# A change to a kernel

A Trainium2 kernel in Tile for eight cores. Each change is traced through the code before it is run; then its result is given, and at the end why.

## The inputs

From the reference program:

~~~python
kernel_name = 'mk_adj_ffn_d1_adj_r2_4711d5'
~~~

The reference program's inputs, by name, type and shape, before any split over the cores:

~~~text
x: bfloat16 [8, 1024, 128]
adj: bfloat16 [8, 1024, 1024]
L0_gnn_W1: bfloat16 [5, 128, 256]
L0_gnn_b1: bfloat16 [5, 256]
L0_gnn_W2: bfloat16 [5, 256, 128]
L0_gnn_b2: bfloat16 [5, 128]
L0_gnn_fusion_w: bfloat16 [5]
L0_ffn_Wr: bfloat16 [128, 8]
L0_ffn_br: bfloat16 [8]
L0_ffn_ln_g: bfloat16 [8, 128]
L0_ffn_ln_b: bfloat16 [8, 128]
L0_ffn_W1: bfloat16 [8, 128, 512]
L0_ffn_b1: bfloat16 [8, 512]
L0_ffn_W2: bfloat16 [8, 512, 128]
L0_ffn_b2: bfloat16 [8, 128]
~~~

## The kernel

This version passes the check below. Parts that the changes do not touch are left out, as marked.

~~~python
import contextlib
import numpy as np
import ml_dtypes
import concourse.bass as bass
import concourse.tile as tile
from concourse import mybir
from concourse.libnrt import (
    PhysicalAddress,
    get_dma_mask_from_physical,
    logical_to_physical_core_id,
)
F32 = mybir.dt.float32
BF = mybir.dt.bfloat16
U32 = mybir.dt.uint32
I32 = mybir.dt.int32
ALU = mybir.AluOpType
ACT = mybir.ActivationFunctionType
AX = mybir.AxisListType
PSUM = bass.MemoryType.PSUM
ENG = mybir.EngineType
GROUPS = [
    list(range(25)),
    [0, 1, 2, 3, 4, 5, 6, 7, 8],
    [0, 9, 10, 11, 12, 13, 14],
    [6, 7, 8, 12, 13, 14],
    [3, 4, 5, 9, 10, 11],
]
EPS = 1e-5
CAP = 64
CAP1 = 64
def input_shard_spec():
    eight = ("core_a", "core_b", "hbm")
    return {"x": (eight, None, None), "adj": (eight, None, None)}
def kernel(tc, ins, outs):
    nc = tc.nc
    v, s, t, g, sp = nc.vector, nc.scalar, nc.tensor, nc.gpsimd, nc.sync
    bf = ml_dtypes.bfloat16
# ... lines 38 to 67 stand in the diff
        tc.tile_pool(name="c", bufs=1) as cp,
        tc.tile_pool(name="w", bufs=2) as wp,
        tc.tile_pool(name="hp", bufs=4) as hp,
        tc.tile_pool(name="ps1", bufs=3, space=PSUM) as ps1,
        tc.tile_pool(name="psy", bufs=3, space=PSUM) as psy,
        tc.tile_pool(name="psm", bufs=2, space=PSUM) as psm,
        contextlib.ExitStack() as stack,
    ):
        stack.enter_context(tc.manual_schedule())
        xt = cp.tile([128, 8, 128], BF, name="xt")
# ... lines 78 to 86 stand in the diff
        rowb = cp.tile([5, 256], BF, name="rowb")
        w1 = cp.tile([128, 8, 512], BF, name="w1")
        w2 = cp.tile([128, 8, 4, 128], BF, name="w2")
        b1r = cp.tile([128, 512], BF, name="b1r")
# ... lines 91 to 113 stand in the diff
        sel = cp.tile([128, 8, 8], BF, name="sel")
        pw = cp.tile([128, 2, 8, 8], BF, name="pw")
        posm, wv = pw[:, 0], pw[:, 1]
        cnt = cp.tile([128, 2], I32, name="cnt")
        colf = cp.tile([128, 8], F32, name="colf")
        colb = cp.tile([128, 10], F32, name="colb")
        wrc = cp.tile([128, 8], F32, name="wrc")
        wrh = cp.tile([128, 2, 8], BF, name="wrh")
        ob = [cp.tile([128, 2, 128], BF, name=f"ob{i}") for i in range(4)]
        ident = cb[:, 0:128]
        tri = cb[:, 128:256]
        cmat = cb[:, 256:384]
        iota8 = fconst[:, 0:8]
        w1d = ins["L0_ffn_W1"].rearrange("e d h -> d e h")
        w2d = ins["L0_ffn_W2"].rearrange("e (p c) d -> p e c d", c=4)
        v.memset(ones[:], 1.0)
        v.memset(wz[:], 0.0)
        v.memset(dum[:], 1.0)
        v.memset(b1r[:], 0.0)
        v.memset(ef[:], 0.0)
# ... lines 134 to 141 stand in the diff
        s.dma_start(out=cb[:], in_=cb_d[:, :])
# ... lines 143 to 149 stand in the diff
        wload(1, 0)
        sp.dma_start(out=io[:].rearrange("p c e -> p (c e)"), in_=io_d[:, :])
        wload(1, 2)
        wload(2, 0)
        wload(1, 4)
        wload(2, 2)
        wload(1, 6)
        wload(2, 4)
        sp.dma_start(out=b2b[:], in_=ins["L0_ffn_b2"][:, :].partition_broadcast(128))
        wload(2, 6)
        sp.dma_start(out=gw1[:], in_=ins["L0_gnn_W1"].rearrange("g d h -> d g h"))
# ... lines 161 to 171 stand in the diff
            pz = psm.tile([128, 256], F32, name="pz", tag="m")
            for _ in range(n):
                t.matmul(pz[:], lhsT=ones[:], rhs=wz[:], start=True, stop=True)
        def full(c):
            return x0[:, c, :] if c < 2 else xt[:, c, :]
        class Route:
            def __init__(self, c0, n):
                self.c0, self.n, self.cs = c0, n, range(c0, c0 + n)
                f = lambda nm, sh, dt=F32: cp.tile([128, n] + sh, dt, name=f"{nm}{c0}")
                self.st, self.mv, self.rr = f("st", [6]), f("mv", [2]), f("rr", [2])
                self.z, self.mx, self.mi = f("z", [8]), f("mx", [8]), f("mi", [8], U32)
                self.oh, self.dl, self.ww = f("oh", [2, 8], BF), f("dl", [1]), f("ww", [2])
                self.wo = f("wo", [2, 8])
                self.xT = cp.tile([128, n, 128], BF, name=f"xT{c0}")
            def stats(self):
                for c in self.cs:
                    v.bn_stats(self.st[:, c - self.c0, :], full(c))
                for c in self.cs:
                    v.bn_aggr(self.mv[:, c - self.c0, :], self.st[:, c - self.c0, :])
                v.tensor_single_scalar(self.rr[:, :, 0], self.mv[:, :, 1], EPS, op=ALU.add)
                v.tensor_scalar(self.rr[:, :, 1], self.mv[:, :, 1], 1.0 + EPS, EPS * EPS, ALU.mult, ALU.add)
            def stats_gen(self):
                for c in self.cs:
                    v.bn_stats(self.st[:, c - self.c0, :], full(c))
                    yield
                for c in self.cs:
                    v.bn_aggr(self.mv[:, c - self.c0, :], self.st[:, c - self.c0, :])
                    yield
                v.tensor_single_scalar(self.rr[:, :, 0], self.mv[:, :, 1], EPS, op=ALU.add)
                yield
                v.tensor_scalar(self.rr[:, :, 1], self.mv[:, :, 1], 1.0 + EPS, EPS * EPS, ALU.mult, ALU.add)
            def root(self):
                s.activation(self.rr[:], self.rr[:], ACT.Sqrt)
            def recip(self):
                v.reciprocal(self.rr[:], self.rr[:])
            def pow_z(self):
                g.tensor_tensor(self.rr[:, :, 0], self.rr[:, :, 0], mhalf[:, 0:self.n], ALU.pow)
            def pow_n(self):
                g.tensor_tensor(self.rr[:, :, 1], self.rr[:, :, 1], mhalf[:, 0:self.n], ALU.pow)
            def pows(self):
                for h in range(2):
                    g.tensor_tensor(self.rr[:, :, h], self.rr[:, :, h], mhalf[:, 0:self.n], ALU.pow)
            def trans(self, eng=s.copy):
                pt = psm.tile([128, self.n, 128], BF, name="pt", tag="m")
# ... lines 216 to 223 stand in the diff
                                 rhs=wrh[:, h, :], start=(h == 0), stop=(h == 1))
            def pick(self, other=lambda: None):
                n, z = self.n, self.z
                v.tensor_tensor(z[:], self.plg[:], self.rr[:, :, 0:1].to_broadcast([128, n, 8]), ALU.mult)
                other()
                v.tensor_tensor(z[:], z[:], brb[:].unsqueeze(1).to_broadcast([128, n, 8]), ALU.add)
                other()
                for i in range(n):
                    v.max(out=self.mx[:, i, :], in_=z[:, i, :])
                other()
                for i in range(n):
                    v.max_index(self.mi[:, i, :], self.mx[:, i, :], z[:, i, :])
                other()
                v.tensor_tensor(self.oh[:], iota8.unsqueeze(1).unsqueeze(1).to_broadcast([128, n, 2, 8]),
                                self.mi[:, :, 0:2].unsqueeze(3).to_broadcast([128, n, 2, 8]), ALU.is_equal)
                other()
# ... lines 240 to 246 stand in the diff
                v.tensor_tensor(posm[:, self.c0:self.c0 + self.n, :], self.pr[:], self.se, ALU.mult)
            def norm(self, cs=None):
                for c in cs or self.cs:
                    i = c - self.c0
                    v.tensor_scalar(xn[:, c, 0:127], full(c)[:, 0:127], self.mv[:, i, 0:1],
                                    self.rr[:, i, 1:2], ALU.subtract, ALU.mult)
            def gap(self):
                v.tensor_tensor(self.dl[:, :, 0], self.mx[:, :, 0], self.mx[:, :, 1], ALU.subtract)
            def sig(self):
                s.activation(self.dl[:], self.dl[:], ACT.Tanh, scale=0.5)
            def weigh(self):
                n = self.n
                g.tensor_scalar(self.ww[:, :, 0], self.dl[:, :, 0], 0.5, 0.5, ALU.mult, ALU.add)
                g.tensor_scalar(self.ww[:, :, 1], self.dl[:, :, 0], -0.5, 0.5, ALU.mult, ALU.add)
                g.tensor_tensor(self.wo[:], self.oh[:], self.ww[:].unsqueeze(3).to_broadcast([128, n, 2, 8]),
                                ALU.mult)
                g.tensor_tensor(wv[:, self.c0:self.c0 + n, :], self.wo[:, :, 0, :], self.wo[:, :, 1, :],
                                ALU.add)
        class Group:
            def __init__(self, gi, pre=""):
                self.gi, self.pre = gi, pre
                one = 1 if pre else 3
                self.xe = wp.tile([128, 8, 2, CAP], BF, name="xe", tag=pre + "xe", bufs=one)
                self.pT = wp.tile([128, 128, 8], BF, name="pT", tag=pre + "pT", bufs=one)
                self.ysb = wp.tile([128, 8, 128], BF, name="ysb", tag=pre + "ysb", bufs=1 if pre else 2)
                self.P, self.Pw, self.h = {}, {}, {}
            def at(self, tile, k):
                if self.pre:
                    return tile[:, bass.ds(self.gi + k, 1), :].rearrange("p o d -> p (o d)")
                return tile[:, self.gi * 2 + k, :]
            def place(self, pos, k):
                P = wp.tile([128, CAP, 8], BF, name="P", tag=self.pre + "P", bufs=2 if self.pre else 6)
                v.tensor_tensor(P[:], io[:], self.at(pos, k).unsqueeze(1).to_broadcast([128, CAP, 8]),
                                ALU.is_equal)
                self.P[k] = P
            def gather(self, k, eng=s.copy):
                pg = psm.tile([128, CAP, 8], F32, name="pg", tag="m")
                t.matmul(pg[:].rearrange("p c e -> p (c e)"), lhsT=self.at(xn, k),
                         rhs=self.P[k][:].rearrange("p c e -> p (c e)"), start=True, stop=True)
                eng(self.xe[:, :, k, :], pg[:].rearrange("p c e -> p e c"))
            def spill(self, q):
                gi = self.gi
                sp.dma_start(out=scr[gi][q].rearrange("k (t e) -> t k e", e=8),
                             in_=pw[:, q, 2 * gi:2 * gi + 2, :])
                if q == 0:
                    self.bc = wp.tile([128, 2, 1024], BF, name="bc", tag="bc")
            def fetch(self, q):
                for k in range(2):
                    sp.dma_start(out=self.bc[k * 64:(k + 1) * 64, q, :],
                                 in_=scr[self.gi][q, k, :].partition_broadcast(64))
# ... lines 297 to 303 stand in the diff
                                self.at(wv, k).unsqueeze(1).to_broadcast([128, CAP, 8]), ALU.mult)
                self.Pw[k] = Pw
            def flip(self):
                ptp = psm.tile([128, 8, 128], BF, name="ptp", tag="m")
                for e in range(8):
                    for k in range(2):
                        t.transpose(ptp[k * 64:(k + 1) * 64, e, :], self.Pw[k][:, :, e], ident)
                v.tensor_copy(self.pT[:].rearrange("p t e -> p e t"), ptp[:])
            def st1(self, e):
                p1 = ps1.tile([128, 4, 128], F32, name="p1")
                for hc in range(4):
                    t.matmul(p1[:, hc, :], lhsT=w1gv[:, e, hc, :],
                             rhs=self.xe[:, e, :, :].rearrange("p k c -> p (k c)"), start=True, stop=True)
                hT = hp.tile([128, 4, 128], BF, name="hT", tag=self.pre + "hT")
                s.activation(hT[:], p1[:], ACT.Gelu)
                self.h[e] = hT
            def st2(self, e, cuts=(0, 4)):
                if e in cuts:
                    self.y = psy.tile([128, 4, 128], F32, name="y", tag="y")
                    self.lo = e
                for hc in range(4):
                    t.matmul(self.y[:, e - self.lo, :], lhsT=self.h[e][:, hc, :], rhs=w2[:, e, hc, :],
                             start=(hc == 0), stop=(hc == 3))
                if e + 1 in cuts or e == 7:
                    v.tensor_tensor(self.ysb[:, self.lo:e + 1, :], self.y[:, 0:e + 1 - self.lo, :],
                                    b2b[:, self.lo:e + 1, :], ALU.add)
            def combine(self, lo=0, hi=8):
                if lo == 0:
                    self.co = [psy.tile([128, 128], F32, name="co", tag="y") for _ in range(2)]
                for e in range(lo, hi):
                    for k in range(2):
                        t.matmul(self.co[k][:], lhsT=self.pT[k * 64:(k + 1) * 64, :, e],
                                 rhs=self.ysb[k * 64:(k + 1) * 64, e, :], start=(e == 0), stop=(e == 7))
            def finish(self):
                for k in range(2):
# ... lines 339 to 345 stand in the diff
            else:
                g.tensor_scalar(mf[:, e, 0:127], cmat[:, 0:127], colf[:, e:e + 1], None, ALU.mult)
# ... lines 348 to 463 stand in the diff
        g3, g2, g1 = Group(3), Group(2), Group(1)
        warm(14)
        r3.stats()
        r3.root()
        r3.recip()
        s.activation(dum[:, 0:1], r3.rr[:, 0, 0:1], ACT.Gelu)
        r3.trans(v.tensor_copy)
        psS = psy.tile([128, 8], F32, name="psS", tag="y")
        t.matmul(psS[:], lhsT=ones[:], rhs=wr[:], start=True, stop=True)
        prow = ps1.tile([128, 16], BF, name="prow", tag="p1")
        t.transpose(prow[:], rows[:], ident[0:16, 0:16])
        v.scalar_tensor_tensor(out=wrc[:], in0=psS[:], scalar=-1.0 / 128, in1=wr[:], op0=ALU.mult, op1=ALU.add)
        v.tensor_copy(colf[:], prow[:, 0:8])
        v.tensor_copy(wrh[:, 0, :], wrc[:])
        v.tensor_copy(mf[:, :, 127], prow[:, 8:16])
        v.tensor_tensor(wrh[:, 1, :], wrc[:], wrh[:, 0, :], ALU.subtract)
        v.tensor_copy(ef[:, :, 127], cb[:, 0:8])
        r3.norm()
        warm(3)
        r3.logits()
        for e in range(4):
            scaled(e)
        it = r12.stats_gen()
        ig = gnn_b()
        skip = lambda i: lambda: next(i, None)
        r3.pick(skip(it))
        warm(6)
        fold(0)
        fold_out(0)
        fold(1)
        fold_out(1)
        r3.rank()
        r12.trans()
        gnn_a()
        scaled(4)
        scaled(5)
        for _ in it:
            pass
        r3.pos()
# ... lines 503 to 523 stand in the diff
            yield
            yield from ig
        ib = between()
        r12.pick(skip(ib))
        r12.gap()
        for _ in ib:
# ... lines 530 to 536 stand in the diff
            r12.rank()
            r12.norm((4,))
            fold_out(5)
            r12.norm((5,))
            r12.pos()
            g2.place(posm, 0)
            g2.place(posm, 1)
            r12.sig()
            r12.weigh()
            gnn_w()
            for q in range(2):
                g2.spill(q)
                g1.spill(q)
            g2.fetch(0)
            g2.fetch(1)
        groups = {3: g3, 2: g2, 1: g1}
        fill = {
# ... lines 554 to 576 stand in the diff
            t.matmul(ptot[:], lhsT=ones[:], rhs=sel[:].rearrange("p c e -> p (c e)"), start=True, stop=True)
            v.tensor_reduce(cnt[:, 0:1], ptot[:], op=ALU.max, axis=AX.X)
        seq = [(gi, e) for gi in (3, 2, 1, 0) for e in range(8)]
        for i, (gi, e) in enumerate(seq[:24]):
            if (gi, e) == (2, 0):
                g0 = groups[0] = Group(0)
            groups[seq[i + 2][0]].st1(seq[i + 2][1])
            groups[gi].st2(e)
            if (gi, e) in fill:
                fill[(gi, e)]()
        big = nc.values_load(cnt[0:1, 0:1], engines=(ENG.PE, ENG.Activation, ENG.DVE, ENG.Pool, ENG.SP),
                             min_val=0, max_val=128)
        with tc.If(big > CAP1, preferred_fallthrough_block=True):
            posf = cp.tile([128, 8, 8], BF, name="posf")
            fb = cp.tile([128, 8, 128], F32, name="fb")
            v.tensor_single_scalar(posf[:], posm, float(-CAP), op=ALU.add)
            with tc.For_i(0, 8, 2) as ci:
                gf = Group(ci, "f")
                for k in range(2):
                    gf.place(posf, k)
                    gf.weight(k)
                for k in range(2):
                    gf.gather(k)
                gf.flip()
                for e in range(8):
                    gf.st1(e)
                    gf.st2(e)
                gf.combine()
                for k in range(2):
                    v.tensor_copy(gf.at(fb, k), gf.co[k][:])
            v.tensor_tensor(x0[:], fb[:, 0:2, :], x0[:], ALU.add)
            v.tensor_tensor(xt[:, 2:4, :], fb[:, 2:4, :], xt[:, 2:4, :], ALU.add)
            for gi in (2, 3):
                v.tensor_tensor(ob[gi][:], fb[:, 2 * gi:2 * gi + 2, :], ob[gi][:], ALU.add)
        for e in range(8):
            if e + 2 < 8:
                g0.st1(e + 2)
            g0.st2(e, (0, 4, 6))
            if e == 0:
                g1.combine()
                g1.finish()
            if e == 2:
                g0.spread()
            if e == 6:
                g0.combine(0, 6)
        g0.combine(6, 8)
        g0.finish()
        for gi in (3, 2, 1, 0):
            s.dma_start(out=out[0].rearrange("(g p k) d -> p g k d", p=128, k=2)[:, gi], in_=ob[gi][:])
        stack.close()
        rcv = cp.tile([128, 8, 4, 2, 128], BF, name="rcv")
        with tc.collective(replica_groups=[list(range(8))], shared_outs=[rcv[:]], sems=4) as cc:
            for arm in tc.SwitchCoreId([ENG.Pool, ENG.SP], n=128):
                r = arm.logical % 8
                node = arm.node_id_4
                root = logical_to_physical_core_id(arm.logical - r, node, trn_type="TRN2")
                me = arm.pa.phys
                if r == 0:
                    cc.wait_entry_barrier(synchronizes=[rcv[:]])
                    tot = 0
                    for q in range(1, 8):
                        o = logical_to_physical_core_id(arm.logical + q, node, trn_type="TRN2")
                        tot += bin(get_dma_mask_from_physical(o, root)).count("1")
                    for gi in (3, 2, 1, 0):
                        cc.wait_inc(cc.sems[gi], tot, acquire=[rcv[:, :, gi]])
                        sp.dma_start(
                            out=out[1:8].rearrange("r (g p k) d -> p g r (k d)", p=128, k=2)[:, gi],
# ... lines 644 to 652 left out
~~~

## The check

Each version is built for the chip and then run in the instruction-level simulator with its race detector on. The run must end, and the outputs must be finite and agree with the reference within bounds. A version can fail by a data race, a semaphore race, a deadlock, NaN or inf, wrong values, a read of memory that it has not written, or a refusal by the build. The simulator fills memory that was never written with NaN and refuses most reads of bytes that still belong to an earlier tile. Tile gives a tile its slot at its first write; tiles of one tag take their slots in the order in which the code first writes them, while other ready work may be reordered; a deadlock over slots is found when the kernel is built. The race detector takes semaphore waits and drains, with what follows from them, as order. Queue order serves between TensorE's matmuls and transposes, except in the row-tile case below; on another engine it does not order a compute instruction's write after an earlier compute instruction's read, whatever the distance. It also counts as data races, when nothing orders them, two engines on one PSUM bank and 32-partition quadrant, reads included; two matmuls from different row tiles of one tiling mode into one bank and quadrant; and two Pool instructions in which different Q7 cores both read or both write the same 16 partitions, the cores being counted from each operand's start partition. A wait on an engine's compute instruction covers its earlier compute instructions. Most reads of SBUF or PSUM bytes last written under another tensor's name are refused, padding included.

## Change 1, to the kernel above

~~~diff
--- before.py
+++ after.py
@@ -38,30 +38,40 @@
     x_in = ins["x"]
     out = outs[0]
     cb_np = np.zeros((128, 384), np.float32)
-    cs_np = np.zeros((25, 256), np.float32)
+    cs_np = np.zeros((128, 256 + 160), np.float32)
     cb_np[:, 0:128] = np.eye(128)
     cb_np[:, 128:256] = np.triu(np.ones((128, 128)))
     cm_ = np.eye(128)
     cm_[127, 0:127] = -1.0
     cb_np[:, 256:384] = cm_
     for n in range(25):
-        cs_np[n, (n % 2) * 128 + n // 2] = 1.0
+        for b in range(4):
+            cs_np[32 * b + n, (n % 2) * 128 + n // 2] = 1.0
+    for gi in range(5):
+        cs_np[gi, 256 + 32 * gi + 25] = 1.0
     cb_d = nc.inline_tensor(cb_np.astype(bf), "k_cb")
     cs_d = nc.inline_tensor(cs_np.astype(bf), "k_cs")
     io_np = np.zeros((128, CAP, 8), np.float32)
     io_np[:, :, :] = (np.arange(CAP) + 1 + CAP1 - CAP)[None, :, None]
     io_d = nc.inline_tensor(io_np.reshape(128, CAP * 8).astype(bf), "k_io")
-    fc = np.zeros((128, 164), np.float32)
-    fc[:, 163] = np.arange(128) % CAP + 1 + CAP1 - CAP
+    fc = np.zeros((128, 96), np.float32)
+    fc[:, 95] = np.arange(128) % CAP + 1 + CAP1 - CAP
     fc[:, 0:8] = np.arange(8)[None, :]
-    cm = np.zeros((25, 5, 25), np.float32)
-    rm = np.zeros((25, 5), np.float32)
+    cm = np.zeros((4, 32, 2, 25), np.float32)
+    eye = np.zeros((4, 32, 25), np.float32)
+    one = np.zeros((4, 32, 2), np.float32)
+    pick = np.zeros((4, 32, 2, 5), np.float32)
     for gi, idx in enumerate(GROUPS):
-        cm[:, gi, idx] = 1.0
-        rm[idx, gi] = 1.0
-    fc[:25, 8:133] = cm.reshape(25, 125)
-    fc[:25, 133:138] = rm
-    fc[:25, 138:163] = np.eye(25)
+        for n in idx:
+            cm[gi % 4, n, gi // 4, idx] = 1.0
+            pick[gi % 4, n, gi // 4, gi] = 1.0
+    for n in range(25):
+        eye[:, n, n] = 1.0
+    one[:, 25, :] = 1.0
+    fc[:, 8:58] = cm.reshape(128, 50)
+    fc[:, 58:83] = eye.reshape(128, 25)
+    fc[:, 83:85] = one.reshape(128, 2)
+    fc[:, 85:95] = pick.reshape(128, 10)
     fc_d = nc.inline_tensor(fc, "k_fc")
     scr = [nc.dram_tensor(f"k_scr{i}", [2, 2, 1024], BF) for i in range(4)]
     with (
@@ -78,9 +88,9 @@
         xv = x_in[0].rearrange("(g p k) d -> p g k d", p=128, k=2)
         xt4 = xt[:].rearrange("p (g k) d -> p g k d", k=2)
         cb = cp.tile([128, 384], BF, name="cb")
-        cs = cp.tile([25, 256], BF, name="cs")
+        cs = cp.tile([128, 416], BF, name="cs")
         io = cp.tile([128, CAP, 8], BF, name="io")
-        fconst = cp.tile([128, 164], F32, name="fconst")
+        fconst = cp.tile([128, 96], F32, name="fconst")
         wr = cp.tile([128, 8], BF, name="wr")
         brb = cp.tile([128, 8], BF, name="brb")
         rows = cp.tile([16, 128], BF, name="rows")
@@ -91,23 +101,29 @@
         b2b = cp.tile([128, 8, 128], BF, name="b2b")
         gw1 = cp.tile([128, 5, 256], BF, name="gw1")
         gw2 = cp.tile([128, 5, 2, 128], BF, name="gw2")
-        s2 = cp.tile([26, 5, 128], BF, name="s2")
-        adjt = cp.tile([25, 25], BF, name="adjt")
-        fwb = cp.tile([32, 5], BF, name="fwb")
-        x25 = cp.tile([25, 128], BF, name="x25")
+        s2 = cp.tile([128, 2, 128], BF, name="s2")
+        b2g = cp.tile([128, 128], BF, name="b2g")
+        adjt = cp.tile([128, 25], BF, name="adjt")
+        fwb = cp.tile([128, 5], BF, name="fwb")
+        x25 = cp.tile([128, 128], BF, name="x25")
         ones = cp.tile([128, 128], BF, name="ones")
         ef = cp.tile([128, 8, 128], BF, name="ef")
-        b1o = cp.tile([128, 4, 512], BF, name="b1o")
+        b1o = cp.tile([128, 2, 512], BF, name="b1o")
         w1g = cp.tile([128, 8, 512], BF, name="w1g")
         w1gv = w1g[:].rearrange("p e (m c) -> p e c m", c=4)
         mf = cp.tile([128, 8, 128], BF, name="mf")
         dum = cp.tile([128, 2], F32, name="dum")
         wz = cp.tile([128, 256], BF, name="wz")
         mhalf = cp.tile([128, 8], F32, name="mhalf")
-        nwp = cp.tile([32, 8], F32, name="nwp")
-        fw32 = cp.tile([32, 5], F32, name="fw32")
-        nwm = cp.tile([25, 5], F32, name="nwm")
-        nt = cp.tile([26, 5, 25], BF, name="nt")
+        nwp = cp.tile([128, 8], F32, name="nwp")
+        fw32 = cp.tile([128, 5], F32, name="fw32")
+        nwm = cp.tile([128, 2], F32, name="nwm")
+        nws = cp.tile([128, 2, 5], F32, name="nws")
+        nwr = cp.tile([128, 2], F32, name="nwr")
+        nt = cp.tile([128, 2, 32], BF, name="nt")
+        an = cp.tile([128, 2, 32], BF, name="an")
+        hgb = cp.tile([128, 10, 32], BF, name="hgb")
+        og = cp.tile([128, 2, 128], BF, name="og")
         xn = cp.tile([128, 8, 128], BF, name="xn")
         x0 = cp.tile([128, 2, 128], F32, name="x0")
         x0b = cp.tile([128, 2, 128], BF, name="x0b")
@@ -134,8 +150,12 @@
         v.memset(xn[:, :, 127:128], 1.0)
         v.memset(mhalf[:], -0.5)
         v.memset(nwp[:], float(np.e))
-        v.memset(nt[:], 1.0)
-        g.memset(b1o[:], 0.0)
+        g.memset(an[:], 0.0)
+        g.memset(an[:, :, 25:26], 1.0)
+        s.memzero(b2g[:])
+        s.memzero(hgb[:])
+        s.memzero(og[:])
+        v.memset(b1o[:], 0.0)
         sp.dma_start(out=xt4[:, 3], in_=xv[:, 3])
         s.dma_start(out=wr[:], in_=ins["L0_ffn_Wr"][:, :])
         sp.dma_start(out=rows[0:8, :], in_=ins["L0_ffn_ln_g"][:, :])
@@ -143,7 +163,7 @@
         sp.dma_start(out=rows[8:16, :], in_=ins["L0_ffn_ln_b"][:, :])
         sp.dma_start(out=xt4[:, 0:3], in_=xv[:, 0:3])
         sp.dma_start(out=b1r[0:8, :], in_=ins["L0_ffn_b1"][:, :])
-        sp.dma_start(out=b1o[127:128], in_=ins["L0_ffn_b1"][1:8:2, :].unsqueeze(0))
+        sp.dma_start(out=b1o[127:128], in_=ins["L0_ffn_b1"][5:8:2, :].unsqueeze(0))
         def wload(which, e):
             dst, src = (w1, w1d) if which == 1 else (w2, w2d)
             sp.dma_start(out=dst[:, e:e + 2], in_=src[:, e:e + 2])
@@ -161,11 +181,13 @@
         sp.dma_start(out=gw2[:], in_=ins["L0_gnn_W2"].rearrange("g (p c) d -> p g c d", c=2))
         g.dma_start(out=fconst[:], in_=fc_d[:, :])
         g.dma_start(out=brb[:], in_=ins["L0_ffn_br"][:].partition_broadcast(128))
-        g.dma_start(out=adjt[:], in_=ins["adj"][0, 0:25, 0:25])
-        g.dma_start(out=fwb[:], in_=ins["L0_gnn_fusion_w"][:].partition_broadcast(32))
-        g.dma_start(out=x25[:], in_=x_in[0, 0:25, :])
+        four = lambda tile: tile[:].rearrange("(b p) m -> b p m", b=4)
+        rep4 = lambda ap: ap.unsqueeze(0).to_broadcast([4] + list(ap.shape))
+        g.dma_start(out=adjt[:], in_=rep4(ins["adj"][0, 0:32, 0:25]))
+        g.dma_start(out=fwb[:], in_=ins["L0_gnn_fusion_w"][:].partition_broadcast(128))
+        g.dma_start(out=x25[:], in_=rep4(x_in[0, 0:32, :]))
         g.dma_start(out=rowb[:], in_=ins["L0_gnn_b1"][:, :])
-        g.dma_start(out=s2[25:26, :, :], in_=ins["L0_gnn_b2"][:, :].unsqueeze(0))
+        g.dma_start(out=b2g[0:5, :], in_=ins["L0_gnn_b2"][:, :])
         g.dma_start(out=cs[:], in_=cs_d[:, :])
         s.activation(dum[:, 0:1], dum[:, 1:2], ACT.Sqrt)
         def warm(n):
@@ -216,8 +238,11 @@
                 for c in self.cs:
                     t.transpose(pt[:, c - self.c0, :], x0b[:, c, :] if c < 2 else xt[:, c, :], ident)
                 eng(self.xT[:], pt[:])
+            def small(self, name):
+                pool, tag = (psm, "m") if self.c0 == 0 else (psy, "y")
+                return pool.tile([128, self.n, 8], F32, name=name, tag=tag)
             def logits(self):
-                self.plg = psm.tile([128, self.n, 8], F32, name="plg", tag="m")
+                self.plg = self.small("plg")
                 for c in self.cs:
                     for h in range(2):
                         t.matmul(self.plg[:, c - self.c0, :], lhsT=self.xT[:, c - self.c0, :],
@@ -240,7 +265,7 @@
                 self.se = sel[:, self.c0:self.c0 + n, :]
                 v.tensor_tensor(self.se, self.oh[:, :, 0, :], self.oh[:, :, 1, :], ALU.add)
             def rank(self):
-                self.pr = psm.tile([128, self.n, 8], F32, name="pr", tag="m")
+                self.pr = self.small("pr")
                 t.matmul(self.pr[:].rearrange("p c e -> p (c e)"), lhsT=tri,
                          rhs=self.se.rearrange("p c e -> p (c e)"), start=True, stop=True)
             def pos(self):
@@ -297,7 +322,7 @@
             def spread(self):
                 v.scalar_tensor_tensor(
                     out=self.pT[:].rearrange("p t e -> p (t e)"), in0=self.bc[:, 0, :],
-                    scalar=fconst[:, 163:164], in1=self.bc[:, 1, :], op0=ALU.is_equal, op1=ALU.mult)
+                    scalar=fconst[:, 95:96], in1=self.bc[:, 1, :], op0=ALU.is_equal, op1=ALU.mult)
             def weight(self, k):
                 Pw = wp.tile([128, CAP, 8], BF, name="Pw", tag=self.pre + "Pw", bufs=2 if self.pre else 4)
                 v.tensor_tensor(Pw[:], self.P[k][:],
@@ -339,7 +364,7 @@
                     c = self.gi * 2 + k
                     res = x0[:, c, :] if self.gi == 0 else xt[:, c, :]
                     v.tensor_tensor(ob[self.gi][:, k, :], self.co[k][:], res, ALU.add)
-        ON_DVE = (3, 5, 7)
+        BIAS_DVE = (5, 7)
         def scaled(e):
             if e < 4:
                 s.activation(mf[:, e, 0:127], cmat[:, 0:127], ACT.Copy, scale=colf[:, e:e + 1])
@@ -348,116 +373,129 @@
         pfs = {}
         def fold(e):
             pf = pfs[e] = ps1.tile([128, 512], F32, name="pf", tag="p1")
-            t.matmul(pf[:], lhsT=mf[:, e, :], rhs=w1[:, e, :], start=True, stop=e in ON_DVE)
-            if e not in ON_DVE:
+            t.matmul(pf[:], lhsT=mf[:, e, :], rhs=w1[:, e, :], start=True, stop=e in BIAS_DVE)
+            if e not in BIAS_DVE:
                 t.matmul(pf[:], lhsT=ef[:, e, :], rhs=b1r[:], start=False, stop=True)
         def fold_out(e):
-            if e in ON_DVE:
-                v.tensor_tensor(w1g[:, e, :], pfs[e][:], b1o[:, e // 2, :], ALU.add)
+            if e == 3:
+                v.tensor_copy(w1g[:, e, :], pfs[e][:])
+            elif e in BIAS_DVE:
+                v.tensor_tensor(w1g[:, e, :], pfs[e][:], b1o[:, e // 2 - 2, :], ALU.add)
             else:
                 s.copy(w1g[:, e, :], pfs[e][:])
         G = type("G", (), {})()
-        rmask = fconst[0:25, 133:138]
         def gnn_a():
-            G.a25 = cp.tile([25, 25], F32, name="a25")
-            G.a5 = cp.tile([25, 5, 25], F32, name="a5")
-            G.deg = cp.tile([25, 4, 5], F32, name="deg")
-            G.mv25 = cp.tile([25, 4], F32, name="mv25")
-            g.tensor_tensor(G.a25[:], adjt[:], fconst[0:25, 138:163], ALU.add)
+            G.a25 = cp.tile([128, 25], F32, name="a25")
+            G.a5 = cp.tile([128, 2, 25], F32, name="a5")
+            G.deg = cp.tile([128, 4, 2], F32, name="deg")
+            G.mv25 = cp.tile([128, 4], F32, name="mv25")
+            g.tensor_tensor(G.a25[:], adjt[:], fconst[:, 58:83], ALU.add)
             g.tensor_tensor(
-                G.a5[:], G.a25[:].unsqueeze(1).to_broadcast([25, 5, 25]),
-                fconst[0:25, 8:133].rearrange("p (g m) -> p g m", g=5), ALU.mult)
+                G.a5[:], G.a25[:].unsqueeze(1).to_broadcast([128, 2, 25]),
+                fconst[:, 8:58].rearrange("p (j m) -> p j m", j=2), ALU.mult)
         def gnn_b():
             deg = G.deg
+            v.tensor_reduce(deg[:, 0, :], G.a5[:], op=ALU.add, axis=AX.X)
+            yield
             v.tensor_copy(fw32[:], fwb[:])
             yield
-            v.tensor_reduce(deg[:, 0, :], G.a5[:], op=ALU.add, axis=AX.X)
+            v.tensor_single_scalar(deg[:, 1, :], deg[:, 0, :], 0.0, op=ALU.is_equal)
             yield
             v.tensor_reduce(nwp[:, 5:6], fw32[:], op=ALU.max, axis=AX.X, negate=True)
             yield
-            v.tensor_single_scalar(deg[:, 1, :], deg[:, 0, :], 0.0, op=ALU.is_equal)
+            v.tensor_tensor(deg[:, 2, :], deg[:, 0, :], deg[:, 1, :], ALU.add)
+            yield
+            v.tensor_scalar(deg[:, 1, :], deg[:, 1, :], -1.0, 1.0, ALU.mult, ALU.add)
+            yield
+            st25 = cp.tile([128, 8], F32, name="st25")
+            v.bn_stats(st25[:, 0:6], x25[:])
+            yield
+            v.tensor_tensor(deg[:, 1, :], deg[:, 1, :], fconst[:, 83:85], ALU.add)
+            yield
+            v.bn_aggr(G.mv25[:, 0:2], st25[:, 0:6])
             yield
             v.tensor_scalar(fw32[:], fw32[:], nwp[:, 5:6], None, ALU.add)
             yield
-            v.tensor_tensor(deg[:, 2, :], deg[:, 0, :], deg[:, 1, :], ALU.add)
-            yield
-            v.tensor_scalar(deg[:, 1, :], deg[:, 1, :], -1.0, 1.0, ALU.mult, ALU.add)
-            yield
-            v.tensor_tensor(deg[:, 1, :], deg[:, 1, :], rmask, ALU.mult)
-            yield
-            st25 = cp.tile([25, 8], F32, name="st25")
-            v.bn_stats(st25[:, 0:6], x25[:])
-            yield
-            v.bn_aggr(G.mv25[:, 0:2], st25[:, 0:6])
-            yield
             v.tensor_single_scalar(G.mv25[:, 2:3], G.mv25[:, 1:2], EPS, op=ALU.add)
+            yield
+            v.tensor_copy(colb[:].rearrange("p (g c) -> p c g", c=2), G.prob[:, :, 0:5])
             yield
         def gnn_c():
             deg = G.deg
-            g.tensor_tensor(deg[:, 3, :], deg[:, 2, :], mhalf[0:25, 0:5], ALU.pow)
+            g.tensor_tensor(deg[:, 3, :], deg[:, 2, :], mhalf[:, 0:2], ALU.pow)
             g.tensor_tensor(deg[:, 3, :], deg[:, 3, :], deg[:, 1, :], ALU.mult)
             G.dinv = deg[:, 3, :]
-            G.an = cp.tile([25, 5, 25], BF, name="an")
-            g.tensor_tensor(G.an[:], G.a5[:], G.dinv.unsqueeze(2).to_broadcast([25, 5, 25]), ALU.mult)
-            g.tensor_tensor(G.mv25[:, 2:3], G.mv25[:, 2:3], mhalf[0:25, 0:1], ALU.pow)
+            g.tensor_tensor(an[:, :, 0:25], G.a5[:], G.dinv.unsqueeze(2).to_broadcast([128, 2, 25]), ALU.mult)
+            g.tensor_tensor(G.mv25[:, 2:3], G.mv25[:, 2:3], mhalf[:, 0:1], ALU.pow)
         def gnn_w():
             g.tensor_tensor(nwp[:, 0:5], nwp[:, 0:5], fw32[:], ALU.pow)
+            g.tensor_tensor(nws[:], nwp[:, 0:5].unsqueeze(1).to_broadcast([128, 2, 5]),
+                            fconst[:, 85:95].rearrange("p (j g) -> p j g", j=2), ALU.mult)
+        def gnn_bias():
+            G.prob = psy.tile([128, 2, 6], BF, name="prob", tag="y")
+            for c in range(2):
+                t.transpose(G.prob[:, c, 0:5], rowb[:].rearrange("g (p c) -> g c p", c=2)[:, c, :],
+                            ident[0:5, 0:5])
         def gnn_d():
-            pn = psm.tile([25, 5, 25], F32, name="pn", tag="m")
-            for gi in range(5):
-                t.matmul(pn[:, gi, :], lhsT=G.an[:, gi, :], rhs=ident[0:25, 0:25], start=True, stop=True)
-            prob = psm.tile([128, 2, 6], BF, name="prob", tag="m")
-            for c in range(2):
-                t.transpose(prob[:, c, 0:5], rowb[:].rearrange("g (p c) -> g c p", c=2)[:, c, :],
-                            ident[0:5, 0:5])
-            v.tensor_tensor(nt[0:25], pn[:], G.dinv.unsqueeze(2).to_broadcast([25, 5, 25]), ALU.mult)
-            G.xg = cp.tile([25, 128], BF, name="xg")
+            pn = psm.tile([128, 2, 32], F32, name="pn", tag="m")
+            for j in range(2):
+                for b in range(4):
+                    q = slice(32 * b, 32 * b + 32)
+                    t.matmul(pn[q, j, :], lhsT=an[q, j, :], rhs=ident[q, q], start=True, stop=True)
+            v.tensor_tensor(nt[:], pn[:], G.dinv.unsqueeze(2).to_broadcast([128, 2, 32]), ALU.mult)
+            G.xg = cp.tile([128, 128], BF, name="xg")
             v.tensor_scalar(G.xg[:], x25[:], G.mv25[:, 0:1], G.mv25[:, 2:3], ALU.subtract, ALU.mult)
-            v.tensor_copy(colb[:].rearrange("p (g c) -> p c g", c=2), prob[:, :, 0:5])
         def gnn_e():
             pagg = psm.tile([128, 5, 25], F32, name="pagg", tag="m")
-            t.matmul(pagg[:].rearrange("p g n -> p (g n)"), lhsT=G.xg[:],
-                     rhs=nt[0:25].rearrange("p g n -> p (g n)"), start=True, stop=True)
+            for gi in range(5):
+                q = slice(32 * (gi % 4), 32 * (gi % 4) + 25)
+                t.matmul(pagg[:, gi, :], lhsT=G.xg[q, :], rhs=nt[q, gi // 4, 0:25], start=True, stop=True)
             G.aggt = cp.tile([128, 5, 25], BF, name="aggt")
             v.tensor_copy(G.aggt[:], pagg[:])
+        def gnn_v():
             v.tensor_reduce(nwp[:, 6:7], nwp[:, 0:5], op=ALU.add, axis=AX.X)
+            v.tensor_reduce(nwr[:], nws[:], op=ALU.add, axis=AX.X)
             v.reciprocal(nwp[:, 7:8], nwp[:, 6:7])
-            v.scalar_tensor_tensor(
-                out=nwm[:], in0=nwp[0:25, 0:5], scalar=nwp[0:25, 7:8], in1=rmask,
-                op0=ALU.mult, op1=ALU.mult)
+            v.tensor_scalar(nwm[:], nwr[:], nwp[:, 7:8], None, ALU.mult)
         def gnn_f():
             ph = psm.tile([128, 5, 2, 25], F32, name="ph", tag="m")
             for gi in range(5):
                 for c in range(2):
-                    t.matmul(ph[:, gi, c, :], lhsT=gw1[:, gi].rearrange("p (m c) -> p c m", c=2)[:, c, :],
+                    t.matmul(ph[:, gi, c, :],
+                             lhsT=gw1[:, gi].rearrange("p (m c) -> p c m", c=2)[:, c, :],
                              rhs=G.aggt[:, gi, :], start=True, stop=True)
-            hg = cp.tile([128, 10, 25], F32, name="hg")
+            hg = cp.tile([128, 10, 25], BF, name="hg")
             v.tensor_tensor(hg[:], ph[:].rearrange("p g c n -> p (g c) n"),
                             colb[:].unsqueeze(2).to_broadcast([128, 10, 25]), ALU.add)
-            G.hgb = cp.tile([128, 10, 25], BF, name="hgb")
-            v.tensor_single_scalar(G.hgb[:], hg[:], 0.0, op=ALU.max)
-        def gnn_g(lo, hi):
-            ps2 = psm.tile([25, 4, 128], F32, name="ps2", tag="m")
-            for gi in range(lo, hi):
-                for c in range(2):
-                    t.matmul(ps2[:, gi - lo, :], lhsT=G.hgb[:, gi * 2 + c, :],
-                             rhs=gw2[:, gi, c, :], start=(c == 0), stop=(c == 1))
-            v.tensor_copy(s2[0:25, lo:hi, :], ps2[:, 0:hi - lo, :])
-        og = cp.tile([25, 5, 128], BF, name="og")
-        def gnn_h(lo, hi):
-            po = psm.tile([25, 4, 128], F32, name="po", tag="m")
-            for gi in range(lo, hi):
-                t.matmul(po[:, gi - lo, :], lhsT=nt[:, gi, :], rhs=s2[:, gi, :], start=True, stop=True)
-            v.scalar_tensor_tensor(
-                out=og[:, lo:hi, :], in0=po[:, 0:hi - lo, :], scalar=0.0,
-                in1=nwm[:, lo:hi].unsqueeze(2).to_broadcast([25, hi - lo, 128]),
-                op0=ALU.max, op1=ALU.mult)
+            v.tensor_single_scalar(hgb[:, :, 0:25], hg[:], 0.0, op=ALU.max)
+        def gnn_g():
+            ps2 = psm.tile([128, 2, 128], F32, name="ps2", tag="m")
+            for step in range(3):
+                for gi in range(5):
+                    q = slice(32 * (gi % 4), 32 * (gi % 4) + 32)
+                    if step == 0:
+                        lhsT, rhs = cs[:, 256 + 32 * gi:288 + 32 * gi], b2g[:]
+                    else:
+                        lhsT, rhs = hgb[:, gi * 2 + step - 1, :], gw2[:, gi, step - 1, :]
+                    t.matmul(ps2[q, gi // 4, :], lhsT=lhsT, rhs=rhs, start=(step == 0), stop=(step == 2))
+            v.tensor_copy(s2[:, 0, :], ps2[:, 0, :])
+            s.copy(s2[0:32, 1, :], ps2[0:32, 1, :])
+        def gnn_h():
+            po = psm.tile([128, 2, 128], F32, name="po", tag="m")
+            for gi in range(5):
+                q = slice(32 * (gi % 4), 32 * (gi % 4) + 32)
+                t.matmul(po[q, gi // 4, :], lhsT=nt[q, gi // 4, :], rhs=s2[q, gi // 4, :],
+                         start=True, stop=True)
+            for q, j in ((slice(0, 128), 0), (slice(0, 32), 1)):
+                v.scalar_tensor_tensor(
+                    out=og[q, j, :], in0=po[q, j, :], scalar=0.0,
+                    in1=nwm[q, j:j + 1].to_broadcast([q.stop, 128]), op0=ALU.max, op1=ALU.mult)
         def gnn_i():
             pfu = psm.tile([128, 2, 128], F32, name="pfu", tag="m")
             for k in range(2):
-                for gi in range(5):
+                for j in range(2):
                     t.matmul(pfu[:, k, :], lhsT=cs[:, k * 128:(k + 1) * 128],
-                             rhs=og[:, gi, :], start=(gi == 0), stop=(gi == 4))
+                             rhs=og[:, j, :], start=(j == 0), stop=(j == 1))
             v.tensor_tensor(x0[:], pfu[:], xt[:, 0:2, :], ALU.add)
             s.copy(x0b[:], x0[:])
         r3, r12, r0 = Route(6, 2), Route(2, 4), Route(0, 2)
@@ -503,21 +541,22 @@
         g3.place(posm, 0)
         g3.place(posm, 1)
         g3.spill(0)
+        r3.gap()
         r12.pow_z()
         scaled(6)
         scaled(7)
         r12.pow_n()
-        warm(3)
+        fold(2)
+        fold_out(2)
         g3.gather(0, v.tensor_copy)
         g3.gather(1)
+        r3.sig()
+        r3.weigh()
         r12.logits()
-        fold(2)
+        gnn_bias()
         fold(3)
-        fold_out(2)
         g3.st1(0)
         g3.st1(1)
-        r3.gap()
-        r3.sig()
         def between():
             yield from (next(ig, None) for _ in range(2))
             fold_out(3)
@@ -530,7 +569,6 @@
             pass
         g3.fetch(0)
         gnn_c()
-        r3.weigh()
         g3.spill(1)
         g3.fetch(1)
         def prep2():
@@ -554,23 +592,24 @@
             (3, 0): lambda: (fold(4), fold_out(4)),
             (3, 1): lambda: (fold(5), prep2()),
             (3, 2): lambda: (fold(6), fold_out(6)),
-            (3, 3): lambda: (fold(7), fold_out(7)),
-            (3, 4): lambda: (g2.gather(0),),
-            (3, 5): lambda: (g2.gather(1), gnn_d()),
-            (3, 6): lambda: (gnn_e(),),
-            (3, 7): lambda: (gnn_f(), r12.norm((2, 3))),
-            (2, 0): lambda: (gnn_g(0, 4), gnn_g(4, 5)),
-            (2, 1): lambda: (gnn_h(0, 4), gnn_h(4, 5), g1.place(posm, 0), g1.place(posm, 1)),
-            (2, 2): lambda: (gnn_i(), r0.stats(), r0.pows(), g3.spread()),
-            (2, 3): lambda: (g3.combine(), g3.finish(), g1.gather(0), r0.trans()),
-            (2, 4): lambda: (g1.gather(1), r0.logits(), r0.pick(), r0.gap()),
-            (2, 5): lambda: (g1.fetch(0), g1.fetch(1)),
-            (2, 6): lambda: (r0.rank(), r0.norm(), r0.pos(), r0.sig(), r0.weigh()),
-            (2, 7): lambda: (g0.place(posm, 0), g0.place(posm, 1), g0.spill(0), g0.spill(1), g0.fetch(0), g0.fetch(1)),
-            (1, 0): lambda: (g2.spread(), count()),
-            (1, 2): lambda: (g0.gather(0),),
+            (3, 3): lambda: (fold(7), fold_out(7), gnn_d()),
+            (3, 4): lambda: (g2.gather(0), gnn_e()),
+            (3, 5): lambda: (g2.gather(1), gnn_f(), gnn_v()),
+            (3, 6): lambda: (gnn_g(),),
+            (3, 7): lambda: (gnn_h(), r12.norm((2, 3))),
+            (2, 0): lambda: (gnn_i(), r0.stats(), r0.pows()),
+            (2, 1): lambda: (r0.trans(), g3.spread()),
+            (2, 2): lambda: (r0.logits(), g1.place(posm, 0), g1.place(posm, 1)),
+            (2, 3): lambda: (g1.gather(0), r0.pick(), r0.gap()),
+            (2, 4): lambda: (g1.gather(1), g3.combine(), g3.finish(), g1.fetch(0), g1.fetch(1)),
+            (2, 5): lambda: (r0.rank(), r0.norm(), r0.pos(), r0.sig(), r0.weigh()),
+            (2, 6): lambda: (g0.place(posm, 0), g0.place(posm, 1),
+                             g0.spill(0), g0.spill(1), g0.fetch(0), g0.fetch(1)),
+            (2, 7): lambda: (g2.spread(), count()),
+            (1, 0): lambda: (g0.gather(0),),
+            (1, 1): lambda: (g0.gather(1),),
             (1, 3): lambda: (g2.combine(), g2.finish()),
-            (1, 4): lambda: (g0.gather(1), g1.spread()),
+            (1, 4): lambda: (g1.spread(),),
         }
         def count():
             ptot = psm.tile([128, 64], F32, name="ptot", tag="m")
~~~

### Trace

1. The diff, hunk by hunk.
 - Constants: `cs_np` becomes [128, 416], with four copies of the 25 rows at 32-partition blocks and selector columns 256+32·gi+25. `fc` shrinks to 96 columns: masks per block and slot j, eye, one, pick, and column 95.
 - Tiles: `s2`, `nt`, `an`, `og`, `hgb`, `b2g`, `adjt`, `x25` and others move to 128 partitions. `b1o` halves.
 - Memsets: `an` on Pool; `b2g`, `hgb`, `og` on ScalarE; `b1o` on VectorE.
 - DMAs: `b1o` takes rows 5 and 7. `adjt` and `x25` load with a `four(...)`/`rep4(...)` broadcast. `b2g` is loaded.
 - Route: `plg` and `pr` use psy tag "y" unless c0 is 0. `spread` reads column 95.
 - Fold: expert 3 takes its bias by matmul; 5 and 7 by `b1o`.
 - GNN: `gnn_d`, `gnn_e`, `gnn_g`, `gnn_h`, `gnn_i` are rewritten over quadrants; `gnn_bias` and `gnn_v` are split off.
 - Order and the `fill` table are rearranged.

2. Constants. cm fills 4·32·2·25, reshaped to 128×50, columns 8..57; eye 58..82; one 83..84; pick 85..94; column 95 the position. The width of 96 holds all of it, and the reads `58:83`, `8:58`, `83:85`, `85:95`, `95:96` match.

3. Fold. Is expert 3 left without its bias? `BIAS_DVE = (5, 7)` makes `fold(3)` issue the second matmul with `ef`/`b1r`, then `v.tensor_copy(w1g[:, e, :], pfs[e][:])`. Experts 5 and 7 index `e // 2 - 2` = 0 and 1, and the DMA's `[5:8:2]` gives rows 5 and 7. Correct.

4. DMA `g.dma_start(out=adjt[:], in_=rep4(...))`. The destination view "(b p) m -> b p m" has steps 32 rows, then 1 row. The Trainium skill's DMA page warns that a non-leading SBUF dim stepping whole partitions is mis-addressed. Here b and p are jointly one uniform step of one row, 128 long, so a builder that merges adjacent dims gives a legal [128, 25]. No printed line decides whether it merges; this stays an open risk.

5. Normalisation. Partition 25 of each block: cm is zero, so deg = 0, the is_equal gives 1, deg2 = 1, deg1 = 1−1+1 = 1, and dinv = 1. `g.memset(an[:, :, 25:26], 1.0)` then survives, since the Pool product writes only `an[:, :, 0:25]`. Partitions 26..31 give dinv 0. With `pn` fully written by M = 32, N = 32, all of `nt` is written before it is read.

6. `gnn_d`: `t.matmul(pn[q, j, :], lhsT=an[q, j, :], rhs=ident[q, q], ...)`. Row tile b writes only quadrant b. For b = 0, 1, 2, 3 the rows 0, 32, 64, 96 meet quadrants 0, 1, 2, 3 of one bank (256 bytes). No two row tiles share a quadrant, for j = 0 or j = 1. Clean.

7. `gnn_e`: `pagg = psm.tile([128, 5, 25], F32, ...)` is 500 bytes, one bank. The loop takes `q = slice(32 * (gi % 4), 32 * (gi % 4) + 25)`, with `lhsT=G.xg[q, :]` of K = 25 and M = 128.
 - gi = 0: row tile 0, output partitions 0..127, columns 0..24.
 - gi = 1: row tile 32, the same 128 partitions, columns 25..49.
 - gi = 2: row tile 64; gi = 3: row tile 96; gi = 4: row tile 0 again.
 Does anything order gi = 0 and gi = 1? Both are TensorE writes into one Tile tile, with no read between; the only reader is `v.tensor_copy(G.aggt[:], pagg[:])` after all five. The Trainium skill's PSUM page says different row tiles may not access one bank at the same time, and that two row tiles of one mode in one bank × quadrant raise the collision. Queue order does not serve across row tiles, so Tile puts no wait there. The four row tiles use one mode, 32 rows by 128 columns. Disjoint columns do not help, because the rule goes by bank and quadrant. This is a PSUM race on all four quadrants.

8. Contrast: `combine` also uses row halves, `self.pT[k * 64:(k + 1) * 64, :, e]`, but into two tiles, `self.co[0]` and `self.co[1]`, each padded to its own bank. The old `gnn_e` was one matmul with K = 25. So the hazard is new with this change.

9. `gnn_g`: K = 128, so one row tile; outputs are column tiles. Its accumulation is interleaved, though. `ps2` is [128, 2, 128] F32, 1 KiB, one bank. At step 0, gi = 0 starts on quadrant 0, j = 0; gi = 4 starts on quadrant 0, j = 1, with `start=(step == 0)`. That second start clears the bits of the whole bank in quadrant 0, the j = 0 columns included. At step 1, gi = 0 runs without start, finds clear bits and overwrites, so row 25 of group 0, which holds `gnn_b2[0]`, is lost. Step 2 accumulates properly. On the chip this gives wrong values if that bias is not zero; the input values are not printed.

10. `gnn_h`: nt, s2 and po all use q, so row tile b meets quadrant b again. gi = 4's start clears quadrant 0 bits, but every group is a single matmul. The `og` writes cover j = 0 fully and partitions 0..31 of j = 1; the rest is zero from `s.memzero(og[:])`. In `gnn_g`, `s2[0:32, 1]` is written before its read.

11. Tag "y", 3 slots. psS, r3 plg, r3 pr, r12 plg, prob are each read before the slot comes round. In (2, 4), y(lo=4) plus two `co` make three, and `finish` releases the two before another y is wanted. No cycle of slots appears.

12. Names. `G.prob` is set in `gnn_bias` before `between` drains `ig`, whose last step reads it. `nws` is written in `gnn_w` within `prep2` at (3, 1), before `gnn_v` at (3, 5). `hgb` columns 25..31 come from the memzero. All are covered.

13. Weighing. The row-tile collision in `gnn_e`, run at (3, 4), holds on every schedule, since no wait can stand between those matmuls. The cleared bits in `gnn_g` at (3, 6) come later. The DMA view is open. The forecast is that the race detector reports the `pagg` writes of gi = 0 and gi = 1.

Verdict before the run: it fails with a data race (chance of passing: 5 in 100).

### Result

The version failed with a data race.

~~~text
concourse.bass_interp.WorkerRaceCondition: Worker process crashed during simulation: 1 (exit code 1), 2 (exit code 1), 3 (exit code 1), 4 (exit code 1), 5 (exit code 1), 6 (exit code 1), 7 (exit code 1), 8 (exit code 1)
Worker 1 raised bass_rust.PsumBankConflict: PSUM bank conflict (core 0): PE WRITE(pagg_557) and the earlier PE WRITE(pagg_557) both use PSUM bank 6, partitions 0-31, and nothing orders them: the earlier instruction is PE instruction #242 and engine PE is only synchronized with PE instructions through #240. PSUM collision: two Tensor Engine matmuls from different row tiles (stationary operands at SBUF partitions 0 and 32, tiling mode 32x128) write the same PSUM bank quadrant (partitions 0-127 and 0-127) without ordering. The PE array runs different row tiles of one tiling mode concurrently; on  [cut]
Prior Instruction I-558 :  PE Matmult wait:S[Activation_88]>=27 out=[dt.float32@pagg_557_set:[[125, 128], [1, 25]]] in=[dt.bfloat16@nt_147_set:[[64, 25], [1, 25]], dt.bfloat16@xg_540_set:[[128, 25], [1, 128]]] start_tensor_calc=True stop_tensor_calc=True tile_size=(32, 128) tile_position=(0, 0) ldweights=False  layer=timed_kernel
Current Instruction I-559 :  PE Matmult out=[dt.float32@pagg_557_set+25:[[125, 128], [1, 25]]] in=[dt.bfloat16@nt_147_set+2048:[[64, 25], [1, 25]], dt.bfloat16@xg_540_set+4096:[[128, 25], [1, 128]]] start_tensor_calc=True stop_tensor_calc=True tile_size=(32, 128) tile_position=(32, 0) ldweights=False  layer=timed_kernel
Prior Instruction Traceback:
File "kernel.py", line 625, in kernel
fill[(gi, e)]()
File "kernel.py", line 596, in <lambda>
(3, 4): lambda: (g2.gather(0), gnn_e()),
File "kernel.py", line 452, in gnn_e
t.matmul(pagg[:, gi, :], lhsT=G.xg[q, :], rhs=nt[q, gi // 4, 0:25], start=True, stop=True)
~~~

## Trying a fix

Step 7 found this fault: PE #242 and I-559 are the `pagg` writes of gi = 0 and gi = 1, row tiles 0 and 32, bank 6. Separate tiles of tag "m", each copied out, supply the order. Step 9's cleared bits in `gnn_g` are mended by running group 4 last.

~~~diff
--- before.py
+++ after.py
@@ -447,10 +447,10 @@
             v.tensor_scalar(G.xg[:], x25[:], G.mv25[:, 0:1], G.mv25[:, 2:3], ALU.subtract, ALU.mult)
         def gnn_e():
-            pagg = psm.tile([128, 5, 25], F32, name="pagg", tag="m")
+            G.aggt = cp.tile([128, 5, 25], BF, name="aggt")
             for gi in range(5):
                 q = slice(32 * (gi % 4), 32 * (gi % 4) + 25)
-                t.matmul(pagg[:, gi, :], lhsT=G.xg[q, :], rhs=nt[q, gi // 4, 0:25], start=True, stop=True)
-            G.aggt = cp.tile([128, 5, 25], BF, name="aggt")
-            v.tensor_copy(G.aggt[:], pagg[:])
+                pagg = psm.tile([128, 25], F32, name="pagg", tag="m")
+                t.matmul(pagg[:], lhsT=G.xg[q, :], rhs=nt[q, gi // 4, 0:25], start=True, stop=True)
+                v.tensor_copy(G.aggt[:, gi, :], pagg[:])
         def gnn_v():
             v.tensor_reduce(nwp[:, 6:7], nwp[:, 0:5], op=ALU.add, axis=AX.X)
@@ -471,12 +471,12 @@
         def gnn_g():
             ps2 = psm.tile([128, 2, 128], F32, name="ps2", tag="m")
-            for step in range(3):
-                for gi in range(5):
-                    q = slice(32 * (gi % 4), 32 * (gi % 4) + 32)
-                    if step == 0:
-                        lhsT, rhs = cs[:, 256 + 32 * gi:288 + 32 * gi], b2g[:]
-                    else:
-                        lhsT, rhs = hgb[:, gi * 2 + step - 1, :], gw2[:, gi, step - 1, :]
-                    t.matmul(ps2[q, gi // 4, :], lhsT=lhsT, rhs=rhs, start=(step == 0), stop=(step == 2))
+            order = [(step, gi) for step in range(3) for gi in range(4)] + [(step, 4) for step in range(3)]
+            for step, gi in order:
+                q = slice(32 * (gi % 4), 32 * (gi % 4) + 32)
+                if step == 0:
+                    lhsT, rhs = cs[:, 256 + 32 * gi:288 + 32 * gi], b2g[:]
+                else:
+                    lhsT, rhs = hgb[:, gi * 2 + step - 1, :], gw2[:, gi, step - 1, :]
+                t.matmul(ps2[q, gi // 4, :], lhsT=lhsT, rhs=rhs, start=(step == 0), stop=(step == 2))
             v.tensor_copy(s2[:, 0, :], ps2[:, 0, :])
             s.copy(s2[0:32, 1, :], ps2[0:32, 1, :])
~~~

Neighbouring `pagg` tiles lie in different banks, and each reuse of a slot waits for the VectorE copy that read the earlier matmul. PSUM stays at eight banks, and every copy follows its matmul in the code, so no slot cycle appears. In `gnn_g`, group 4 starts only when group 0 is complete, so its clearing of bits loses nothing. The open risk is a later race or wrong value that the stop at (3, 4) hid. Chance of passing: 77 in 100.

The patched version passed the check.

The run bears out that no two `pagg` writes of different row tiles now meet unordered in one bank and quadrant; the patched version was not run on a chip. The patch cures the fault. Its text "each copied out, supply the order" is inexact for neighbours: they are kept apart by bank, and only tiles that reuse a slot are ordered by a copy. With two slots, at most two of the `pagg` matmuls can be in flight together, and five copies replace one. The `gnn_g` hunk was not tested alone.

## Why change 1 failed

The rule comes from the Trainium skill's PSUM page: matmuls from different row tiles of one tiling mode must not write one PSUM bank and quadrant unordered. Before the change, `gnn_e` was a single matmul with `lhsT=G.xg[:]` over 25 partitions, so it had one row tile. The fault is not the simulator's alone: the page measured error 1004 for such pairs at 4 or more fp32 columns, and each write here has 25.

The trace in hindsight. Step 7 decided it, and names the reported pair. Only its "so Tile puts no wait there" gives a wrong reason: Tile puts no wait because it leaves two TensorE accesses to one bank to queue order, and that order does not serve across row tiles. Recounted: 500 bytes for `pagg`, 256 for `pn`, 1 KiB for `ps2`; all hold.

Step 4 is false: "The destination view "(b p) m -> b p m" has steps 32 rows" describes `four`, which is never called; the line is `out=adjt[:]`, so the doubt has no ground. Step 1 repeats it in "`four(...)`/`rep4(...)`", and step 13 in "The DMA view is open". Step 1 is also wrong that `hgb` and `b2g` move to 128 partitions: `hgb` already had 128 and only widens from 25 to 32 columns, and `b2g` is new. Step 11's list omits the `pr` of `r12.rank()`, also on tag "y".

Step 9's second fault stands in the code of change 1. The patched version does not have it: in `order`, the three steps of group 4 come after those of groups 0 to 3. Its effect on the outputs was not run.

To carry over. When matmuls take their operands from different row tiles of one tiling mode, check that no two of them from different row tiles write the same PSUM bank and quadrant unordered, even at disjoint columns.
